# A change to a kernel

A Trainium2 kernel in raw Bass. Each change is traced through the code before it is run; then its result is given, and at the end why.

## The inputs

From the reference program:

~~~python
kernel_name = 'mk_adaln_ffn_d2_seqx_r4_fc2c5a'
~~~

The reference program's inputs, by name, type and shape:

~~~text
x: float32 [128, 64, 256]
cond_1024: float32 [128, 256]
L0_cond_W: float32 [256, 512]
L0_cond_b: float32 [256]
L0_cond_alpha: float32 [256]
L0_ffn_clip_x: float32 [1]
L0_ffn_clip_down: float32 [1]
L0_ffn_w_gate: float32 [704, 256]
L0_ffn_w_up: float32 [704, 256]
L0_ffn_w_down: float32 [256, 704]
L1_cond_w_q: float32 [256, 256]
L1_cond_b_q: float32 [256]
L1_cond_w_k: float32 [256, 256]
L1_cond_b_k: float32 [256]
L1_cond_w_v: float32 [256, 256]
L1_cond_b_v: float32 [256]
L1_cond_w_o: float32 [256, 256]
L1_cond_b_o: float32 [256]
L1_cond_w_f1: float32 [256, 1024]
L1_cond_b_f1: float32 [1024]
L1_cond_w_f2: float32 [1024, 256]
L1_cond_b_f2: float32 [256]
L1_cond_w_ada: float32 [256, 1536]
L1_cond_b_ada: float32 [1536]
L1_ffn_weight: float32 [256, 256]
L1_ffn_bias: float32 [256]
~~~

## The kernel

This version passes the check below. Parts that the changes do not touch are left out, as marked.

~~~python
import math
from contextlib import ExitStack
import numpy as np
import concourse.bass as bass
from concourse import mybir
F32 = mybir.dt.float32
BF16 = mybir.dt.bfloat16
I32 = mybir.dt.int32
F8 = mybir.dt.float8e4
ALU = mybir.AluOpType
ACT = mybir.ActivationFunctionType
AX = mybir.AxisListType
P = 128
B, T, D = 128, 64, 256
C = D // P
ROWS = B * T
INNER = 704
IC = -(-INNER // P)
FF = 1024
FC = FF // P
HEADS, HD = 16, 16
PAIRS = HEADS // 2
NG = 16
GR = ROWS // NG
GT = GR // P
# ... lines 26 to 31 stand in the diff
EPS = 1e-7
MAX_TANH = float(np.float32(1.0 - 1e-5))
CLIP = math.atanh(MAX_TANH)
# ... lines 35 to 37 left out
def _beta(a, b):
    return math.exp(math.lgamma(a) + math.lgamma(b) - math.lgamma(a + b))
TO_HEADS = _beta(HD / 2, 0.5) / _beta(D / 2, 0.5)
# ... lines 41 to 45 left out
ADA_ROWS = (2, 5, 3, 4, 0, 1)
# ... lines 47 to 52 left out
    def wait(self, back=0):
# ... lines 54 to 61 left out
    def sb(self, name, shape, dt=F32):
        return self.ctx.enter_context(self.nc.sbuf_tensor(self.prefix + name, shape, dt))
# ... lines 64 to 72 left out
def recurrence(nc, dr, k):
    U = 8
    H = U // 2
    KEEP = 3 + PAIRS // 2 + 8
    DH = INNER // 2
    ctx = ExitStack()
    with ctx:
# ... lines 80 to 146 left out
        def _(sp):
            def load(half, at):
                sp.dma_start(xrow[:, half * H:(half + 1) * H, :], dr["x"][:, at:at + H, :]).then_inc(x_loaded[half], 16)
# ... lines 150 to 162 left out
            for q in range(PAIRS // 2):
                r = slice(q * 2 * HD, (q + 1) * 2 * HD)
                sp.dma_start(k["wo"][r, :, :], dr["L1_cond_w_o"].rearrange("(q c r) n -> q r c n", q=PAIRS // 2, c=C)[q]).then_inc(loaded["keep"], 16)
            with nc.allow_non_contiguous_dma(reason="vectors of a few hundred values, once"):
# ... lines 167 to 172 left out
            for n in range(T // H):
                half = n % 2
                if (n + 2) * H < T:
                    sp.wait_ge(x_turned, (n + 1) * H)
                    load(half, (n + 2) * H)
                for c in range(C):
                    sp.wait_ge(h_ready[c], (n + 1) * H + 1)
                sp.dma_start(k["hs"][:, n:n + 1, :, :].rearrange("p g c r -> p (g c r)"),
                             hring[:, :, half * H:(half + 1) * H, :].rearrange("p c t b -> p c (t b)")).then_inc(h_stored[half], 16)
                if n == 9:
                    sp.wait_ge(dcol_ready, 1)
                    with nc.allow_non_contiguous_dma(reason="256 values, once"):
# ... lines 185 to 190 left out
            for half in range(2):
                sp.wait_ge(h_stored[half], 16 * (T // U))
        @block.tensor
        def _(pe):
            pe.wait_ge(ident_ready, 2)
            pe.wait_ge(loaded["w0"], 16)
            for half in range(2):
                for ic in range(2 * half, 2 * half + 2):
                    for oc in range(C):
                        at = (ic - 2 * half) * D + oc * P
                        last = nc.tensor.transpose(gsum[0][half][:, at:at + P], w0[:, oc, ic * P:(ic + 1) * P], k["ident"][:, :])
                last.then_inc(first_turned, 1)
            pe.wait_ge(loaded["cond"], 16)
            for cc in range(C):
                last = nc.tensor.transpose(gsum[1][0][:, cc * P:(cc + 1) * P], cond[:, cc * P:(cc + 1) * P], k["ident"][:, :])
# ... lines 206 to 220 left out
            def transpose(t):
                if t % H == 0:
                    pe.wait_ge(x_loaded[(t % U) // H], (t // U + 1) * 16)
                if t >= 2:
                    pe.wait_ge(xt_ready, t - 1)
                for c in range(C):
                    last = nc.tensor.transpose(xps[t % 2][:, c * P:(c + 1) * P], xrow[:, t % U, c * P:(c + 1) * P], k["ident"][:, :])
                last.then_inc(x_turned, 1)
# ... lines 229 to 236 left out
            def turn_down(half):
                pe.wait_ge(wdq_ready, 2 * C)
                pe.wait_ge(w_kept, 4 + 2 * (half + 1))
                for j in range(3 * half, 3 * half + 3):
                    n = min(P, INNER - j * P)
                    for rc in range(C):
                        at = (j % 3) * D + rc * P
# ... lines 244 to 250 left out
                        last = nc.tensor.transpose(turned[0][:, cc * D + rc * P:cc * D + (rc + 1) * P], wmq[:, rc, cc * P:(cc + 1) * P], k["ident"][:, :])
# ... lines 252 to 289 left out
        def _(pool):
            pool.memset(k["ident"][:, :], 0.0).then_inc(ident_ready, 1)
# ... lines 292 to 332 left out
        def _(dve):
# ... lines 334 to 421 left out
            for half in range(2):
                dve.wait_ge(first_turned, half + 1)
                nc.vector.tensor_copy(k["w0t"][:, 2 * half:2 * half + 2, :], gsum[0][half][:, :].rearrange("p (c n) -> p c n", c=2)).then_inc(w0t_ready, 1)
# ... lines 425 to 454 left out
            for c in range(C):
                dve.wait_ge(h_ready[c], T + 1)
            nc.vector.tensor_reduce(out=hmax[:, 0:1], in_=hring[:, :, U - 1, :], axis=AX.XY, op=ALU.max,
                                    apply_absolute_value=True).then_inc(max_step, 1)
            dve.wait_ge(max_step, T)
            nc.vector.tensor_tensor(k["rmax"][:, 0:1], k["rmax"][:, 0:1], hmax[:, 0:1], ALU.max).then_inc(fold_step, 1)
            dve.wait_ge(fold_step, T // U + 5)
# ... lines 462 to 476 left out
def hidden(nc, dr, k):
    ctx = ExitStack()
    with ctx:
# ... lines 480 to 521 left out
        def hidden_done(eng, n):
            g, j = n // IC, n % IC
            if j in BY_POOL:
                eng.wait_ge(pool_hid, g * len(BY_POOL) + BY_POOL.index(j) + 1)
# ... lines 526 to 530 left out
        def _(sp):
            def load_bias(n):
                at = ADA_ROWS[n]
                sp.dma_start(bada[:, n % 2, :], dr["L1_cond_b_ada"].rearrange("(a n) -> a n", a=1).broadcast_to([P, 6 * D])[:, at * D:(at + 1) * D]).then_inc(bada_loaded[n % 2], 16)
# ... lines 535 to 577 left out
        def _(pe):
            pe.wait_ge(wide_ready, 1)
            nc.tensor.transpose(pg[0][:, 0:P], wide[:, :], k["ident"][:, :]).then_inc(turned, 1)
            pe.wait_ge(scale_ready, 1)
            for g in range(NG):
                pe.wait_ge(xq_ready, g + 1)
                for j in range(IC):
                    n = g * IC + j
                    if n >= NB:
                        if (n - NB) % IC in BY_POOL:
                            pe.wait_ge(up_ready, (n - NB) // IC * len(BY_POOL) + BY_POOL.index((n - NB) % IC) + 1)
# ... lines 589 to 605 left out
            nc.tensor.transpose(pg[0][:, 0:P], wide[:, :], k["ident"][:, :]).then_inc(turned, 1)
        @block.scalar
        def _(act):
            nc.scalar.activation(k["csig"][:, :], k["clips"][:, :], ACT.Sigmoid).then_inc(sig, 1)
            nc.scalar.preload_act_table(ACT.Silu)
            def round_to(g):
                if g >= 2:
                    act.wait_ge(xq_ready, g - 1)
                nc.scalar.activation(rounded[:, g % 2, :, :], k["hs"][:, g, :, :], ACT.Copy,
                                     bias=ROUND, scale=k["xinv"][:, 0:1]).then_inc(rounded_ready, 1)
# ... lines 616 to 624 left out
            for g in range(NG):
                for j in range(IC):
# ... lines 627 to 630 left out
                    nc.scalar.activation(silu[:, n % 4, :], pg[n % NB][:, :], ACT.Silu, scale=k["wxscale"][:, j:j + 1]).then_inc(silu_ready, 1)
                    if j in BY_POOL:
                        if g >= 1:
                            act.wait_ge(pool_hid, (g - 1) * len(BY_POOL) + BY_POOL.index(j) + 1)
                        nc.scalar.activation(up[:, BY_POOL.index(j), :], pu[n % NB][:, :], ACT.Copy,
                                             scale=k["wxscale"][:, IC + j:IC + j + 1]).then_inc(up_ready, 1)
# ... lines 637 to 639 left out
        def _(dve):
            c = Chain(dve, dve_step)
            def everywhere(n, src):
                c.do(nc.vector.tensor_reduce(out=col[:, 0:1], in_=src, axis=AX.X, op=ALU.max))
                spread_column(nc, wide[:, :], k["ident"][:, :], col[:, 0:1]).then_inc(wide_ready, 1)
# ... lines 645 to 695 left out
def ffn(nc, dr, k):
    ctx = ExitStack()
    with ctx:
# ... lines 699 to 714 left out
        pt = pmt[:, D:2 * D]
# ... lines 716 to 783 left out
        def _(pe):
# ... lines 785 to 788 left out
                    last = nc.tensor.transpose(pmt[:, D + rc * P:D + (rc + 1) * P], f1[:, f % 2, rc, :], k["ident"][:, :])
# ... lines 790 to 800 left out
            for n in range(NG):
                pe.wait_ge(floor_ready, n + 1)
                pe.wait_ge(whole_ready, 2 * (n + 1))
                for half in range(2):
                    at = 2 * n + half
                    if at >= 4:
                        pe.wait_ge(down_read, at - 3)
                    for r in range(2):
                        rows = slice((2 * half + r) * P, (2 * half + r + 1) * P)
# ... lines 810 to 822 left out
            pe.wait_ge(aggr, T)
            for v in range(2):
                for h in range(2):
                    last = nc.tensor.matmul(pmt[h * T:(h + 1) * T, v * T:(v + 1) * T], mvt[:, :, v], k["ident"][:, :].rearrange("p (m h) -> p h m", h=2)[:, h, :],
                                            start=True, stop=True)
            last.then_inc(mv_turned, 1)
        @block.scalar
        def _(act):
            def pair(n, q):
                return place[order[n]][:, 2 * q:2 * q + 2, :]
            def level(n, q):
                if q == 0 and order[n] in SPILLED:
                    act.wait_ge(hid_loaded[SPILLED.index(order[n])], 16)
                nc.scalar.activation(pair(n, q), pair(n, q), ACT.Copy, bias=ROUND, scale=k["hinv"][:, 0:1]).then_inc(level_ready, 1)
# ... lines 837 to 841 left out
            for n in range(NG + 1):
# ... lines 843 to 852 left out
                if 4 <= n < FC + 4:
# ... lines 854 to 857 left out
                    nc.scalar.activation(ff[:, (n - 4) % 3, D:2 * D], pt, ACT.Copy).then_inc(f1t_ready, 1)
                if n == FC + 7:
# ... lines 860 to 863 left out
                    for v in range(2):
                        nc.scalar.activation(k["bg"][0:1, v * D:(v + 1) * D], pb[0:1, v * D:(v + 1) * D], ACT.Copy, scale=float(v + 1)).then_inc(w12_kept, 1)
        @block.gpsimd
        def _(pool):
# ... lines 868 to 873 left out
            def add_x(n, half):
                pool.wait_ge(down_read, 2 * n + half + 1)
# ... lines 876 to 879 left out
                pool.tensor_tensor(xout[:, n % 2, 2 * half:2 * half + 2, :], scaled[:, half, :, :],
                                   xin[:, n % 2, 2 * half:2 * half + 2, :], ALU.add).then_inc(xout_ready, 1)
# ... lines 882 to 888 left out
        def _(dve):
# ... lines 890 to 902 left out
            def scale_rows(n, half):
                dve.wait_ge(down_ready, 2 * n + half + 1)
                if n >= 1:
                    dve.wait_ge(xout_ready, 2 * (n - 1) + half + 1)
# ... lines 907 to 947 left out
class NormScales:
# ... lines 949 to 964 left out
    def scalar_root(self, act):
# ... lines 966 to 969 left out
        c.add(nc.scalar.activation(v["r"], v["lv"], ACT.Exp, scale=-0.5))
# ... lines 971 to 994 left out
    def vector_scale(self, dve):
# ... lines 996 to 998 left out
        c.do(nc.vector.scalar_tensor_tensor(t["at"], t["lw"], 0.5, t["d"], ALU.mult, ALU.mult))
        c.do(nc.vector.tensor_tensor(t["s"], t["at"], t["rn"], ALU.mult))
# ... lines 1001 to 1003 left out
    def vector_norm(self, dve):
        nc, k, t = self.nc, self.k, self.v
        mean, scale, shift = k["mv"][:, self.cols, 0], k["ln"][:, self.cols, 0], k["ln"][:, self.cols, 1]
        c = Chain(dve, self.sem("ln_dve"), 15)
        dve.wait_ge(self.sem("ln_act"), 6)
        c.do(nc.vector.tensor_tensor(scale, t["s"], t["r"], ALU.mult))
        nc.vector.scalar_tensor_tensor(shift, mean, -1.0, scale, ALU.mult, ALU.mult).then_inc(self.sem("ln"), 1)
# ... lines 1011 to 1013 left out
def gate_rows(ap, g, half):
    return ap[bass.ds(g * GB, GB), :].rearrange("(j h) d -> h j d", h=2)[half:half + 1, :, :].broadcast_to([T, GT, D])
# ... lines 1016 to 1043 left out
        self.S = {n: t[:, :] for n, t in self.sc.items()}
# ... lines 1045 to 1054 left out
class MlpOnPool:
# ... lines 1056 to 1058 left out
        pool, S, s = self.pool, self.z.S, self.s
# ... lines 1060 to 1064 left out
        pool, S, s = self.pool, self.z.S, self.s
# ... lines 1066 to 1070 left out
        pool, S, s = self.pool, self.z.S, self.s
# ... lines 1072 to 1079 left out
        pool, S, s, sq = self.pool, self.z.S, self.s, self.k["sq"]
# ... lines 1081 to 1091 left out
        pool, S, s, sq = self.pool, self.z.S, self.s, self.k["sq"]
# ... lines 1093 to 1110 left out
        pool, S, s = self.pool, self.z.S, self.s
# ... lines 1112 to 1122 left out
    def quotients(self, g):
# ... lines 1124 to 1127 left out
        elif self.t:
            pool.wait_ge(self.t["qkt_ready"], NG * 2 * C)
        pool.tensor_tensor(self.blocks(z.q0), self.blocks(z.x2), self.spread(z.brec), ALU.mult, saturate=False).then_inc(s["v_ready"], 1)
    def products(self, g):
        pool, z, s = self.pool, self.z, self.s
        if g + 2 < NG:
            pool.wait_ge(s["xa_ready"], (g + 3) * GT)
        pool.wait_ge(s["v_ready"], g + 1)
# ... lines 1136 to 1142 stand in the diff
        self.nc, self.pe, self.k, self.z, self.s, self.t = nc, pe, k, z, s, t
    def turn_u(self, g):
# ... lines 1145 to 1150 left out
        for c in range(C):
            for j in range(GT):
                last = nc.tensor.transpose(z.fT[:, c * GR + j * P:c * GR + (j + 1) * P], z.u[g % 2][:, j, c * P:(c + 1) * P], k["ident"][:, :])
        last.then_inc(s["utp_ready"], 1)
    def wide(self, g):
        nc, pe, k, z, s = self.nc, self.pe, self.k, self.z, self.s
# ... lines 1157 to 1163 stand in the diff
                pe.wait_ge(s["y2_ready"], (g - 1) * GT + j + 1)
            nc.tensor.matmul(z.fW[:, j, :], z.first[:, :], z.parts[:, 0:2 * D], start=True, stop=False)
# ... lines 1166 to 1170 left out
    def turn_xd(self, g):
# ... lines 1172 to 1177 left out
        for c in range(C):
            for j in range(GT):
                last = nc.tensor.transpose(z.fM[:, c * GR + j * P:c * GR + (j + 1) * P], z.xd[:, j, c * P:(c + 1) * P], k["ident"][:, :])
# ... lines 1181 to 1190 left out
class MlpOnScalar:
    def __init__(self, nc, act, k, z, s, t):
        self.nc, self.act, self.k, self.z, self.s, self.t = nc, act, k, z, s, t
    def norms_u(self, g):
        nc, act, z, s, S = self.nc, self.act, self.z, self.s, self.z.S
# ... lines 1196 to 1205 left out
        c.add(nc.scalar.activation(S["ru"], S["lu"], ACT.Exp, scale=-0.5))
    def root_quad(self, g):
        nc, act, s, S = self.nc, self.act, self.s, self.z.S
# ... lines 1209 to 1213 left out
        c.add(nc.scalar.activation(S["rq"], S["lq"], ACT.Exp, scale=-0.5))
    def norms_y(self, g):
        nc, act, z, s, S = self.nc, self.act, self.z, self.s, self.z.S
        if g == 0 and self.t:
            act.wait_ge(self.t["pv_ready"], NG * GB)
# ... lines 1219 to 1228 left out
        c.add(nc.scalar.activation(S["ry"], S["ly"], ACT.Exp, scale=-0.5))
# ... lines 1230 to 1238 left out
    def tanh_parts(self, g):
        nc, act, z, s, S = self.nc, self.act, self.z, self.s, self.z.S
# ... lines 1241 to 1246 left out
        c.add(nc.scalar.activation(S["rn"], S["la"], ACT.Exp, scale=-0.5))
        c.do(nc.scalar.activation(S["n"], S["la"], ACT.Exp, scale=0.5))
        c.do(nc.scalar.activation(S["e"], S["n"], ACT.Exp, scale=-2.0))
        c.do(nc.scalar.activation(S["l1"], S["e"], ACT.Ln, bias=z.ones[:, 0:1]))
        c.add(nc.scalar.activation(S["inv"], S["l1"], ACT.Exp, scale=-1.0))
    def inverse(self, g):
        nc, act, s, S = self.nc, self.act, self.s, self.z.S
# ... lines 1254 to 1259 left out
        c.add(nc.scalar.activation(S["iden"], S["ld"], ACT.Exp, scale=-1.0))
    def scaled_u(self, g):
        nc, act, z, s = self.nc, self.act, self.z, self.s
        act.wait_ge(s["su_ready"], g + 1)
        for j in range(GT):
            nc.scalar.activation(z.u[g % 2][:, j, :], z.u[g % 2][:, j, :], ACT.Copy, scale=z.sc["su"][:, j:j + 1]).then_inc(s["us_ready"], 1)
    def turned_u(self, g):
        nc, act, z, s = self.nc, self.act, self.z, self.s
        act.wait_ge(s["utp_ready"], g + 1)
        if g >= 1:
            act.wait_ge(s["w_ready"], g * GT)
        elif self.t:
            act.wait_ge(self.t["qkv_ready"], NG * GT)
        for c in range(C):
            nc.scalar.activation(z.ut[:, c, :], z.fT[:, c * GR:(c + 1) * GR], ACT.Copy).then_inc(s["ut_ready"], 1)
    def scaled_a(self, g):
# ... lines 1276 to 1278 left out
        for j in range(GT):
            nc.scalar.activation(z.a[g % 2][:, j, :], z.a[g % 2][:, j, :], ACT.Copy, scale=z.sc["B"][:, j:j + 1]).then_inc(s["ab_ready"], 1)
    def turned_xd(self, g):
        nc, act, z, s = self.nc, self.act, self.z, self.s
        act.wait_ge(s["xdp_ready"], g + 1)
# ... lines 1284 to 1290 stand in the diff
    def __init__(self, nc, dve, k, z, s, t):
        self.nc, self.dve, self.k, self.z, self.s, self.t = nc, dve, k, z, s, t
    def flat(self, x):
# ... lines 1294 to 1314 left out
    def quads(self, g):
        nc, dve, k, z, s, S = self.nc, self.dve, self.k, self.z, self.s, self.z.S
        for j in range(GT):
# ... lines 1318 to 1322 left out
            nc.vector.tensor_tensor_reduce(out=z.junk[4], in0=z.fW[:, j, D:2 * D], in1=z.u[g % 2][:, j, :], scale=1.0, scalar=0.0,
# ... lines 1324 to 1328 left out
    def outer(self, g):
        nc, dve, k, z, s, S = self.nc, self.dve, self.k, self.z, self.s, self.z.S
# ... lines 1331 to 1338 left out
        elif self.t:
            dve.wait_ge(self.t["qk_ready"], NG * GT)
# ... lines 1341 to 1351 left out
    def gate_sums(self, g):
        nc, dve, z, s = self.nc, self.dve, self.z, self.s
        dve.wait_ge(s["a_ready"], g + 1)
        for j in range(GT):
# ... lines 1356 to 1359 left out
            nc.vector.tensor_tensor_reduce(out=z.junk[3], in0=z.a[g % 2][:, j, :], in1=z.x1_row(g, j), scale=2.0, scalar=0.0,
# ... lines 1361 to 1384 left out
    def result(self, g):
        nc, dve, z, s = self.nc, self.dve, self.z, self.s
        for h in range(2):
            dve.wait_ge(s["mx_ready"], 2 * g + h + 1)
            if h == 0:
                dve.wait_ge(s["xin_loaded"], (g + 1) * 16)
# ... lines 1391 to 1397 stand in the diff
        nc, dve, k, z, s, t = self.nc, self.dve, self.k, self.z, self.s, self.t
        if g == 0 and self.t:
# ... lines 1400 to 1418 left out
def attention_mlp(nc, dr, k, out):
    ctx = ExitStack()
    with ctx:
        m = Mem(nc, ctx, "t_")
        QKV = 3 * D
        VW = 2 * HD + 1
# ... lines 1425 to 1432 left out
        qk = m.sb("qk", [P, GT, 2 * D])
        qt = m.sb("qt", [P, C, GR])
# ... lines 1435 to 1441 stand in the diff
        yo = m.sb("yo", [P, GT, D])
        a = m.sb("a", [P, GT, D])
# ... lines 1444 to 1453 left out
        sb = m.sb("sb", [P, 3 * GT])
# ... lines 1455 to 1458 left out
        S = {n: t[:, :] for n, t in sc.items()}
        fA = m.ps("fA", [P, 1024])
        fB = m.ps("fB", [P, 1024])
        bank = m.ps("bk", [P, GT, 512])
        bk = [bank[:, i, :] for i in range(GT)]
        names = ("xf_loaded", "xb_loaded", "gb_loaded", "sc_loaded", "sh_loaded", "qbd_loaded", "pool_start", "const_ready", "pool_tail", "act_tail", "act_u", "act_y",
                 "xhat_ready", "um_ready", "u_ready", "xt_ready", "ut_ready", "un_ready", "su_ready", "qkv_ready",
                 "y_ready", "ysq_ready", "hs_ready", "tot_ready", "lnh_ready", "rn_ready", "sb_ready", "fac_ready", "qk_ready",
                 "vbd_ready", "qkt_ready", "qts_ready", "kpar_ready", "score_ready", "exp_ready", "pv_ready", "rden_ready",
# ... lines 1468 to 1473 left out
        def rows4(flat, at):
            return flat[:, at:at + GT * D].rearrange("p (j d) -> p j d", d=D)
        flat_o = o[:, :, :].rearrange("p e d -> p (e d)")
        flat_ot = ot[:, :, :, :].rearrange("p c e t -> p (c e t)")
        flat_xf = xf[:, :, :].rearrange("p j d -> p (j d)")
        flat_y = y[:, :, :].rearrange("p j w -> p (j w)")
# ... lines 1480 to 1485 stand in the diff
        z = MlpTiles(k, u=(u[:, :, :], xf[:, :, :]), a=(rows4(flat_y, GT * D), rows4(flat_y, 2 * GT * D)), scb=scb[:, :, :], shb=shb[:, :, :],
                     gb=rows4(flat_ysq, 0), ut=ut[:, :, :], y2=rows4(flat_y, 0), x2=rows4(flat_qt, 0), q0=flat_qk[:, 0:GT * D // 4].bitcast(F8).rearrange("p (j d) -> p j d", d=D),
# ... lines 1488 to 1492 left out
                     sc={n: m.sb("z_" + n, [P, GT]) for n in MLP_SMALL}, fT=fA, fW=bank, fM=fB)
# ... lines 1494 to 1500 left out
        def once(stage, g):
            if 0 <= g < NG and (stage.__func__, g) not in issued:
                issued.add((stage.__func__, g))
                stage(g)
# ... lines 1505 to 1512 left out
        def by_batch(x):
            return x.rearrange("p (b t) -> p b t", t=T)
        @block.sync
        def _(sp):
            def load(g):
                sp.dma_start(xf[:, :, :], row_group(k["x_dram"], g)).then_inc(s["xf_loaded"], 16)
            def batch_rows(dst, part, g, loaded):
                for h in range(2):
                    sp.dma_start(dst[h * T:(h + 1) * T, :, :], gate_rows(k["g_dram"][ADA_ROWS.index(part)], g, h)).then_inc(s[loaded], 16)
# ... lines 1522 to 1531 left out
            def second_rows(dst, part, g, loaded):
                for h in range(2):
                    sp.dma_start(dst[h * T:(h + 1) * T, :, :], gate_rows(k["g_dram"][ADA_ROWS.index(part)], g, h)).then_inc(zs[loaded], 16)
# ... lines 1535 to 1549 left out
            for i in range(NG + 1):
                head, front, mid, tail = stages(i)
# ... lines 1552 to 1554 left out
                if mid:
# ... lines 1556 to 1565 left out
                if mid:
# ... lines 1567 to 1569 left out
                if front:
                    sp.wait_ge(s["qts_ready"], (i + 1) * C)
                    if i == 0:
                        sp.wait_ge(s["zero_ready"], 1)
# ... lines 1574 to 1580 stand in the diff
                    second_gate(i - 1)
                if 2 <= i + 1 < NG:
# ... lines 1583 to 1589 left out
        def _(pool):
# ... lines 1591 to 1653 left out
            for t in (vbd[:, :, :, :, :], qbd[:, :, :, :]):
                start.do(pool.memset(t, 0.0))
            start.do(pool.memset(vbd[0:T, :, :, :, 2 * HD].rearrange("p j h (q c) -> p (j h) q c", c=2)[:, :, :, 0], 1.0))
            pool.memset(vbd[T:2 * T, :, :, :, 2 * HD].rearrange("p j h (q c) -> p (j h) q c", c=2)[:, :, :, 1], 1.0).then_inc(s["zero_ready"], 1)
            pool.wait_ge(s["zero_ready"], 1)
            for i in range(NG + 1):
                head, front, mid, tail = stages(i)
                if head:
# ... lines 1662 to 1664 left out
                if head:
# ... lines 1666 to 1668 left out
                if front:
                    pool.wait_ge(s["fac_ready"], i + 1)
                    if i >= 1:
                        pool.wait_ge(s["qkt_ready"], i * 2 * C)
                    for j in range(GT):
                        pool.tensor_tensor(qk[:, j, :].rearrange("p (h d) -> p h d", d=HD), y[:, j, 0:2 * D].rearrange("p (h d) -> p h d", d=HD),
                                           fac[:, 3 * j:3 * j + 2, :].rearrange("p q h -> p (q h)").unsqueeze(2).broadcast_to([P, 2 * HEADS, HD]),
                                           ALU.mult).then_inc(s["qk_ready"], 1)
                if i == NG:
                    once(second.clip_u, 0)
                if head:
                    clip_u(i + 1)
                if mid:
# ... lines 1682 to 1687 left out
            for i in range(NG + 4):
                once(second.scaled_norms, i - 2)
                once(second.products, i - 4)
# ... lines 1691 to 1700 left out
        def _(pe):
            second = MlpOnTensor(nc, pe, k, z, zs, s)
            def turn_x(g):
# ... lines 1704 to 1706 left out
                for c in range(C):
                    for j in range(GT):
                        last = nc.tensor.transpose(fA[:, c * GR + j * P:c * GR + (j + 1) * P], u[:, j, c * P:(c + 1) * P], k["ident"][:, :])
# ... lines 1710 to 1724 stand in the diff
                    if e == 0:
# ... lines 1726 to 1734 stand in the diff
                    if j == 0:
                        pe.wait_ge(s["ut_ready"], (i + 1) * C)
                    if j == 1 and i >= 2:
                        pe.wait_ge(s["yo_ready"], (i - 1) * C)
                    if j >= 2:
                        pe.wait_ge(s["y_ready"], i * GT + (j - 1))
                    dst = (fA, fB)[j % 2]
                    for w0, w1 in ((0, 512), (512, QKV)):
                        for c in range(C):
# ... lines 1744 to 1770 stand in the diff
                    if front:
                        pe.wait_ge(s["y_ready"], (i + 1) * GT)
                    for e in range(GB):
                        if e % 4 == 0:
                            pe.wait_ge(s["o_ready"], 2 * ((i - 1) * GB + e + 4))
                        last = nc.tensor.transpose(fB[:, e * P:(e + 1) * P], o[:, e, :], k["ident"][:, :])
# ... lines 1777 to 1784 stand in the diff
                        for c in range(C):
                            last = nc.tensor.matmul(fB[:, j * D:(j + 1) * D], ot[:, c, 2 * j:2 * j + 2, :].rearrange("p e t -> p (e t)"), k["wo"][:, c, :],
# ... lines 1787 to 1793 left out
            for i in range(NG + 5):
# ... lines 1795 to 1797 left out
                once(second.turn_u, i)
        @block.scalar
        def _(act):
# ... lines 1801 to 1812 left out
            def turned_u(g):
                act.wait_ge(s["xt_ready"], g + 1)
                if g >= 1:
                    act.wait_ge(s["qkv_ready"], g * GT)
                for c in range(C):
                    nc.scalar.activation(ut[:, c, :], fA[:, c * GR:(c + 1) * GR], ACT.Copy).then_inc(s["ut_ready"], 1)
            def norms_u(g):
# ... lines 1820 to 1824 left out
                c.add(nc.scalar.activation(S["ru"], S["lu"], ACT.Exp, scale=-0.5))
            def turn(i):
                head, front, mid, tail = stages(i)
                def square_y(j):
                    act.wait_ge(s["y_ready"], i * GT + (j + 1))
# ... lines 1830 to 1840 stand in the diff
                    for j in range(GT):
                        if j == 0:
                            act.wait_ge(s["a_ready"], g + 1)
# ... lines 1844 to 1848 left out
                def tanh_parts():
# ... lines 1850 to 1853 left out
                    c.add(nc.scalar.activation(S["rn"], S["la"], ACT.Exp, scale=-0.5))
                    c.do(nc.scalar.activation(S["n"], S["la"], ACT.Exp, scale=0.5))
                    c.do(nc.scalar.activation(S["e"], S["n"], ACT.Exp, scale=-2.0))
                    c.do(nc.scalar.activation(S["l1"], S["e"], ACT.Ln, bias=ones[:, 0:1]))
                    c.add(nc.scalar.activation(S["inv"], S["l1"], ACT.Exp, scale=-1.0))
                def inverse():
                    act.wait_ge(s["den_ready"], g + 1)
                    c.do(nc.scalar.activation(S["ld"], S["den"], ACT.Ln))
                    c.add(nc.scalar.activation(S["iden"], S["ld"], ACT.Exp, scale=-1.0))
                def scaled_a():
                    act.wait_ge(s["mob_ready"], g + 1)
                    for j in range(GT):
                        nc.scalar.activation(x1_row(g, j), a[:, j, :], ACT.Copy, scale=sc["B"][:, j:j + 1]).then_inc(s["ab_ready"], 1)
# ... lines 1867 to 1874 stand in the diff
                        once(second.norms_u, 0)
                    if i == NG and e == 5:
# ... lines 1877 to 1889 left out
                    if front and e == 4:
                        act.wait_ge(s["tot_ready"], i + 1)
                        nc.scalar.activation(rnh[:, :], hsum[:, :], ACT.Ln, bias=eps2[:, 0:1]).then_inc(s["lnh_ready"], 1)
                        act.wait_ge(s["lnh_ready"], i + 1)
# ... lines 1894 to 1908 stand in the diff
                        for par in range(2):
                            nc.scalar.activation(kpar[:, cc, :, par, :], by_batch(bk[C + cc][:, :]), ACT.Copy,
                                                 scale=k["mask"][:, par:par + 1]).then_inc(s["kpar_ready"], 1)
                if head:
                    squares_u(i + 1)
                if mid:
# ... lines 1915 to 1919 left out
                if head:
                    norms_u(i + 1)
                if mid:
# ... lines 1923 to 1927 left out
                    cy.add(nc.scalar.activation(S["ry"], S["ly"], ACT.Exp, scale=-0.5))
            turned_u(0)
# ... lines 1930 to 1934 left out
            for i in range(NG + 5):
# ... lines 1936 to 1948 left out
                once(second.turned_u, i - 1)
# ... lines 1950 to 1959 left out
        def _(dve):
# ... lines 1961 to 1971 left out
            def turn(i):
                head, front, mid, tail = stages(i)
                def gated():
# ... lines 1975 to 1981 left out
                    for j in range(GT):
                        if i >= 3 or j:
                            dve.wait_ge(s["xa_ready"], (i - 2) * GT + j)
                        nc.vector.tensor_tensor_reduce(out=junk4[:, :], in0=a[:, j, :], in1=xb[:, j, :], scale=1.0, scalar=0.0,
                                                       op0=ALU.mult, op1=ALU.add, accum_out=sc["xa"][:, j:j + 1]).then_inc(s["xa_ready"], 1)
                def product(j):
                    dst = (fA, fB)[j % 2]
                    if j == 0:
                        dve.wait_ge(s["su_ready"], i + 1)
                        if mid:
# ... lines 1992 to 1994 left out
                def head_norms(j):
                    dve.wait_ge(s["ysq_ready"], i * GT + (j + 1))
                    nc.vector.tensor_reduce(out=hsum[:, j * 3 * HEADS:(j + 1) * 3 * HEADS], in_=ysq[:, j % 2, :].rearrange("p (h d) -> p h d", d=HD),
                                            axis=AX.X, op=ALU.add).then_inc(s["hs_ready"], 1)
                def output(e):
                    ps = bk[2 + e % 2][:, 0:PAIRS * VW].rearrange("p (q c w) -> p q c w", c=2, w=VW)
                    dve.wait_ge(s["pv_ready"], (i - 1) * GB + e + 1)
                    nc.vector.reciprocal(rden[:, e % 2, :, :], ps[:, :, :, 2 * HD]).then_inc(s["rden_ready"], 1)
                    dve.wait_ge(s["rden_ready"], (i - 1) * GB + e + 1)
                    for c in range(2):
                        r = slice(c * T, (c + 1) * T)
                        nc.vector.tensor_tensor(o[r, e, :].rearrange("p (q a d) -> p q a d", a=2, d=HD),
                                                ps[r, :, c, 0:2 * HD].rearrange("p q (a d) -> p q a d", a=2),
                                                rden[r, e % 2, :, :].unsqueeze(3).broadcast_to([T, PAIRS // 2, 2, HD]), ALU.mult).then_inc(s["o_ready"], 1)
# ... lines 2009 to 2023 left out
                if front:
# ... lines 2025 to 2031 left out
                if front:
                    product(1)
                    head_norms(0)
                if mid:
# ... lines 2036 to 2038 left out
                if front:
                    product(2)
                    head_norms(1)
                if head:
                    modulate(i + 1)
                if mid:
                    output(1)
                if front:
                    product(3)
                    head_norms(2)
                if mid:
                    output(2)
                if front:
# ... lines 2052 to 2054 left out
                if mid:
# ... lines 2056 to 2058 left out
                if front:
# ... lines 2060 to 2064 left out
                if mid:
# ... lines 2066 to 2069 left out
                if mid:
# ... lines 2071 to 2078 left out
                if front:
                    for c in range(C):
                        dve.wait_ge(s["qkt_ready"], i * (2 * C) + (c + 1))
                        if i >= 1 and c == 0:
                            dve.wait_ge(s["qbd_loaded"], i * (4 * 16))
                        nc.vector.tensor_copy(qt[:, c, :], bk[c][:, :]).then_inc(s["qts_ready"], 1)
                    for a_ in range(2):
                        for h in range(2):
                            r, w = slice(h * T, (h + 1) * T), slice(a_ * T, (a_ + 1) * T)
                            if a_ == 0 and h == 0:
# ... lines 2089 to 2091 left out
                                if mid:
                                    dve.wait_ge(s["pv_ready"], i * GB)
# ... lines 2094 to 2199 left out
~~~

## The check

Each version is built for the chip and then run in the instruction-level simulator with its race detector on. The run must end, and the outputs must be finite and agree with the reference within bounds. A version can fail by a data race, a semaphore race, a deadlock, NaN or inf, wrong values, a read of memory that it has not written, or a refusal by the build. The simulator fills memory that was never written with NaN and refuses most reads of bytes that still belong to an earlier tile.

## Change 1, to the kernel above

~~~diff
--- before.py
+++ after.py
@@ -26,6 +26,7 @@
 GB = GR // T
 BLK = 32
 NBLK = D // BLK
+EPAIRS = GB // 2
 QMAX = 127.0
 ROUND = 1.5 * 2.0 ** 23
 GRID_ROUND = 1.5 * 2.0 ** 20
@@ -1136,7 +1137,7 @@
         if g >= 1:
             pool.wait_ge(s["xdp_ready"], g)
         elif self.t:
-            pool.wait_ge(self.t["score_ready"], NG * GB)
+            pool.wait_ge(self.t["score_ready"], NG * EPAIRS)
         pool.tensor_tensor(self.blocks(z.xd), self.blocks(z.q0), self.spread(z.bmax), ALU.mult).then_inc(s["xd_ready"], 1)
 class MlpOnTensor:
     def __init__(self, nc, pe, k, z, s, t):
@@ -1157,7 +1158,7 @@
         if g == 0:
             pe.wait_ge(s["split"], 8)
         if g == 0 and self.t:
-            pe.wait_ge(self.t["exp_ready"], NG * GB)
+            pe.wait_ge(self.t["exp_ready"], NG * EPAIRS)
             pe.wait_ge(self.t["o_ready"], 2 * NG * GB)
         for j in range(GT):
             if g >= 1:
@@ -1284,7 +1285,7 @@
         if g >= 1:
             act.wait_ge(s["mx_ready"], 2 * g)
         elif self.t:
-            act.wait_ge(self.t["score_ready"], NG * GB)
+            act.wait_ge(self.t["score_ready"], NG * EPAIRS)
         for c in range(C):
             nc.scalar.activation(z.xdt[:, c, :], z.fM[:, c * GR:(c + 1) * GR], ACT.Copy).then_inc(s["xdt_ready"], 1)
 class MlpOnVector:
@@ -1391,7 +1392,7 @@
                 if g >= 1:
                     dve.wait_ge(s["stored"], g * 16)
                 elif self.t:
-                    dve.wait_ge(self.t["score_ready"], NG * GB)
+                    dve.wait_ge(self.t["score_ready"], NG * EPAIRS)
             nc.vector.tensor_tensor(z.res[:, 2 * h:2 * h + 2, :], z.fM[:, h * 512:(h + 1) * 512].rearrange("p (j d) -> p j d", j=2),
                                     z.xin[:, 2 * h:2 * h + 2, :], ALU.add).then_inc(s["res_ready"], 1)
     def norm(self, g):
@@ -1435,7 +1436,7 @@
         qbd = m.sb("qbd", [P, C, 4, GR])
         kpar = m.sb("kpar", [P, C, GB, 2, T])
         vbd = m.sb("vbd", [P, GT, 2, PAIRS, VW])
-        pt = m.sb("pt", [P, 2, 2 * D])
+        ptile = m.sb("pt", [P, 4 * D])
         rden = m.sb("rden", [P, 2, PAIRS // 2, 2])
         o = m.sb("o", [P, GB, P])
         ot = m.sb("ot", [P, C, GB, T])
@@ -1480,6 +1481,7 @@
         flat_ysq = ysq[:, :, :].rearrange("p j w -> p (j w)")
         flat_qk = qk[:, :, :].rearrange("p j w -> p (j w)")
         flat_qt = qt[:, :, :].rearrange("p c r -> p (c r)")
+        pt = (ptile[:, :], flat_qt)
         flat_qbd = qbd[:, :, :, :].rearrange("p c q r -> p (c q r)")
         flat_kpar = kpar[:, :, :, :, :].rearrange("p c e a t -> p (c e a t)")
         flat_vbd = vbd[:, :, :, :, :].rearrange("p j h q w -> p (j h q w)")
@@ -1574,7 +1576,7 @@
                     for p in range(4):
                         r = slice(32 * p, 32 * p + 32)
                         sp.dma_start(qbd[r, :, p, :], qt[r, :, :]).then_inc(s["qbd_loaded"], 16)
-            sp.wait_ge(s["score_ready"], NG * GB)
+            sp.wait_ge(s["score_ready"], NG * EPAIRS)
             sp.dma_start(z.xin, row_group(k["x_dram"], 0)).then_inc(zs["xin_loaded"], 16)
             for i in range(NG + 5):
                 if 1 <= i - 1 < NG:
@@ -1710,15 +1712,16 @@
                 last.then_inc(s["xt_ready"], 1)
             def turn(i):
                 head, front, mid, tail = stages(i)
-                def scores(e):
-                    if e == 0:
+                def scores(n):
+                    if n == 0:
                         pe.wait_ge(s["qbd_loaded"], i * (4 * 16))
                         pe.wait_ge(s["kpar_ready"], i * (2 * C))
-                    if e >= 2:
-                        pe.wait_ge(s["exp_ready"], (i - 1) * GB + (e - 1))
-                    for c in range(C):
-                        last = nc.tensor.matmul(bk[e % 2][:, c * 4 * T:(c + 1) * 4 * T], kpar[:, c, e, :, :].rearrange("p a t -> p (a t)"),
-                                                qbd[:, c, :, e * T:(e + 1) * T], start=True, stop=True)
+                    else:
+                        pe.wait_ge(s["exp_ready"], (i - 1) * EPAIRS + n)
+                    for e in (2 * n, 2 * n + 1):
+                        for c in range(C):
+                            last = nc.tensor.matmul(bk[e % 2][:, c * 4 * T:(c + 1) * 4 * T], kpar[:, c, e, :, :].rearrange("p a t -> p (a t)"),
+                                                    qbd[:, c, :, e * T:(e + 1) * T], start=True, stop=True)
                     last.then_inc(s["score_ready"], 1)
                 def values(e):
                     j, h = e // 2, e % 2
@@ -1726,9 +1729,10 @@
                         pe.wait_ge(s["vbd_ready"], i * 4)
                     if e >= 2:
                         pe.wait_ge(s["o_ready"], 2 * ((i - 1) * GB + e - 1))
-                    pe.wait_ge(s["exp_ready"], (i - 1) * GB + (e + 1))
+                    pe.wait_ge(s["exp_ready"], (i - 1) * EPAIRS + (e // 2 + 1))
                     for p in range(0, PAIRS, 2):
-                        last = nc.tensor.matmul(bk[2 + e % 2][:, p * VW:(p + 2) * VW], pt[:, e % 2, p * T:(p + 2) * T],
+                        at = e % 2 * PAIRS * T + p * T
+                        last = nc.tensor.matmul(bk[2 + e % 2][:, p * VW:(p + 2) * VW], pt[e // 2 % 2][:, at:at + 2 * T],
                                                 vbd[:, j, h, p:p + 2, :].rearrange("p c w -> p (c w)"), start=True, stop=True)
                     last.then_inc(s["pv_ready"], 1)
                 def products(j):
@@ -1744,27 +1748,31 @@
                             last = nc.tensor.matmul(dst[:, w0:w1], ut[:, c, j * P:(j + 1) * P], k["wqkv"][:, c, w0:w1],
                                                     start=(c == 0), stop=(c == C - 1))
                     last.then_inc(s["qkv_ready"], 1)
-                def turn_qk(b):
-                    for j in range(GT):
-                        last = nc.tensor.transpose(bk[b][:, j * P:(j + 1) * P], qk[:, j, b * P:(b + 1) * P], k["ident"][:, :])
-                    last.then_inc(s["qkt_ready"], 1)
                 if front:
                     products(0)
-                for e in range(GB + 1):
-                    if i == NG and e == 7:
-                        once(second.turn_u, 0)
-                    if mid and e < GB:
-                        scores(e)
-                    if mid and e >= 1:
-                        values(e - 1)
-                    if front and e < GT - 1:
-                        products(e + 1)
+                if mid:
+                    scores(0)
                 if front:
-                    pe.wait_ge(s["qk_ready"], (i + 1) * GT)
-                    if mid:
-                        pe.wait_ge(s["exp_ready"], i * GB)
-                    for b in range(C):
-                        turn_qk(b)
+                    products(1)
+                if mid:
+                    values(0)
+                    values(1)
+                if front:
+                    products(2)
+                if mid:
+                    scores(1)
+                if front:
+                    products(3)
+                if mid:
+                    for n in range(2, EPAIRS):
+                        scores(n)
+                        values(2 * n - 2)
+                        values(2 * n - 1)
+                if i == NG:
+                    once(second.turn_u, 0)
+                if mid:
+                    values(GB - 2)
+                    values(GB - 1)
                 if head:
                     turn_x(i + 1)
                 if mid:
@@ -1777,8 +1785,16 @@
                         if e % 4 == 3:
                             last.then_inc(s["otp_ready"], 1)
                 if front:
-                    for b in range(C, 2 * C):
-                        turn_qk(b)
+                    if mid:
+                        pe.wait_ge(s["exp_ready"], i * EPAIRS)
+                    for half in range(2):
+                        for j in range(GT):
+                            if half == 0:
+                                pe.wait_ge(s["qk_ready"], i * GT + j + 1)
+                            for b in (2 * half, 2 * half + 1):
+                                last = nc.tensor.transpose(bk[b][:, j * P:(j + 1) * P], qk[:, j, b * P:(b + 1) * P], k["ident"][:, :])
+                                if j == GT - 1:
+                                    last.then_inc(s["qkt_ready"], 1)
                 if mid:
                     pe.wait_ge(s["ot_ready"], i * C)
                     for j in range(GT):
@@ -1830,11 +1846,11 @@
                     if i >= 1 or j >= 2:
                         act.wait_ge(s["hs_ready"], i * GT + (j - 1))
                     nc.scalar.activation(ysq[:, j % 2, :], y[:, j, :], ACT.Square).then_inc(s["ysq_ready"], 1)
-                def exponentials(e):
-                    act.wait_ge(s["score_ready"], (i - 1) * GB + (e + 1))
-                    if e >= 2:
-                        act.wait_ge(s["pv_ready"], (i - 1) * GB + (e - 1))
-                    nc.scalar.activation(pt[:, e % 2, :], bk[e % 2][:, :], ACT.Exp, scale=1.0 / math.sqrt(HD)).then_inc(s["exp_ready"], 1)
+                def exponentials(n):
+                    act.wait_ge(s["score_ready"], (i - 1) * EPAIRS + (n + 1))
+                    if n >= 2:
+                        act.wait_ge(s["pv_ready"], (i - 1) * GB + 2 * (n - 1))
+                    nc.scalar.activation(pt[n % 2], bank[:, 0:2, :].rearrange("p r n -> p (r n)"), ACT.Exp, scale=1.0 / math.sqrt(HD)).then_inc(s["exp_ready"], 1)
                 g = i - 2
                 c = Chain(act, s["act_tail"], 8 * g)
                 def norms_a():
@@ -1867,8 +1883,8 @@
                 if i == NG + 1:
                     return {"norms_a": norms_a, "tanh_parts": tanh_parts, "inverse": inverse, "scaled_a": scaled_a}
                 for e in range(GB):
-                    if mid:
-                        exponentials(e)
+                    if mid and e in (0, 2, 3, 5):
+                        exponentials((0, 2, 3, 5).index(e))
                     if front and e < GT:
                         square_y(e)
                     if i == NG and e == 3:
@@ -1894,15 +1910,15 @@
                         nc.scalar.activation(rnh[:, :], rnh[:, :], ACT.Exp, scale=-0.5).then_inc(s["rn_ready"], 1)
                     if tail and i <= NG and e == 6:
                         scaled_a()
+                if head:
+                    turned_u(i + 1)
+                if i == NG:
+                    once(second.turned_u, 0)
                 if mid:
                     for cc in range(C):
                         act.wait_ge(s["otp_ready"], (i - 1) * C + (cc + 1))
                         nc.scalar.activation(ot[:, :, 4 * cc:4 * cc + 4, :].rearrange("p c e t -> p e c t"),
                                              fB[:, cc * GR:(cc + 1) * GR].rearrange("p (e c t) -> p e c t", c=C, t=T), ACT.Copy).then_inc(s["ot_ready"], 1)
-                if head:
-                    turned_u(i + 1)
-                if i == NG:
-                    once(second.turned_u, 0)
                 if front:
                     for cc in range(C):
                         act.wait_ge(s["qkt_ready"], i * (2 * C) + (C + cc + 1))
~~~

### Trace

1. The hunks in order:
 - `EPAIRS = GB // 2` = 4.
 - Four waits in the Mlp classes (`products`, `wide`, `turned_xd`, `result`) go from `NG * GB` to `NG * EPAIRS` on `score_ready`/`exp_ready`.
 - `pt` [P,2,512] becomes `ptile` [P,1024] plus `pt = (ptile[:, :], flat_qt)`, so the second slot is `qt`.
 - The SP wait before `z.xin` is rescaled.
 - `scores(n)` fills bk[0] and bk[1] per pair, and `values` indexes the new `pt`.
 - PE order is unrolled; `turn_qk` goes, and the q transposes move behind the `o` transposes with per-j `qk_ready` waits.
 - `exponentials(n)` reads two banks at once, issued at e = 0, 2, 3, 5.
 - `turned_u` moves ahead of the `ot` copies on ACT.

2. Totals. Mid turns are i = 1..16. Each increments `score_ready` and `exp_ready` four times, giving 64 = `NG * EPAIRS`. The printed waits on these two all use the new scale: `i * EPAIRS`, `(i - 1) * EPAIRS + n`, `(e // 2 + 1)`. `pv_ready` stays at 8 a turn and `o_ready` at 16.

3. Shapes. `bank[:, 0:2, :]` is 1024 fp32 over two 2 KiB banks; both `pt` entries are [P,1024] fp32. The Trainium skill's errata page says one instruction may read several PSUM banks, and its ScalarE limit for PSUM is 4K free elements. Bank r lands at column 512r. In `values`, `at = e % 2 * 512 + p * 64` with width 128: for e=5, p=6, pt[0] columns 896:1024. Correct, and in bounds. SBUF use is unchanged, as `ptile` has the 1024 columns of the old `pt`.

4. Does `exponentials(1)` overwrite `qt` while the qbd DMA still reads it? In turn i, `scores(0)` waits `qbd_loaded` i*64, meaning all four DMAs of each of the i groups so far. `exponentials(1)` waits `score_ready` (i-1)*4+2, set by `scores(1)` later on PE. The DMA reads have ended, so no overlap there.

5. Does DVE write `qt` in turn i while `values(6)`, `values(7)` still read pt[1]? The copy waits `qkt_ready` i*4+1, raised by a transpose issued after `values(GB - 1)` on PE, and the Trainium skill's TensorE page has matmuls finish in program order. `output` also waits `pv_ready` per batch on DVE. Nothing reads the old probabilities after that copy.

6. Slot reuse within a turn. n=2 rewrites pt[0] after `pv_ready` (i-1)*8+2, so values 0 and 1 are finished. n=3 waits +4, so values 2 and 3 are finished. n=0 in the next turn needs `scores(0)`, which PE issues after the last turn's values.

7. Banks 0 and 1. `scores(n)`, n≥1, waits n exponentials of this turn: both banks have been read. For n=0, the DVE copies out of banks 0 and 1 precede `qts_ready`, the DMA, then `qbd_loaded`. The moved transposes wait `exp_ready` i*4 before writing them.
 Banks 2 and 3: `values(e)`, e≥2, waits outputs through e-2; e=0,1 follow `kpar_ready`, meaning ACT has read them. The half-1 transposes follow the `o` transposes, whose last wait is `o_ready` 2*((i-1)*8+8), so DVE has read both banks.

8. q/k counts. Half 0 increments `qkt_ready` at j=3 for b=0 then b=1, half 1 for b=2 then b=3. DVE waits +1, +2 and ACT +3, +4, matching the banks each reads. `qk_ready` i*4+j+1 matches one increment per j on Pool, and `transpose` reads only that j.

9. Can the interleave deadlock? Middle turn i=5, counting within the turn.
 - PE: products0, scores0, products1, values0/1 (need exp(0)).
 - products2 needs y 1, scores1 needs exp(0), products3 needs y 2.
 - ACT: exp(0), square_y(0), square_y(1), then exp(1) needs scores1.
 - square_y(2) needs y 3; DVE reaches product(2) with qkv 3 given and at most output(0) ahead, whose pv is set.
 - exp(2) needs scores2 and pv 2; scores2 needs exp(1).
 - values2 needs output(0), values3 output(1); DVE's head_norms(1) in between needs square_y(1), already done.
 - square_y(3) needs product(3), past output(1), which needs pv 2.
 - At e=4 ACT waits `tot_ready`. values 4 and 5 need no exponential after exp(2), so PE can reach pv 6 with exp(3) unissued. The older order had pv 5 at most there, so DVE has no less.
 - exp(3) needs scores3 and pv 4; both come before values 4 on PE.
 No cycle in the printed lines.

10. The end of the turn. `turn_x` precedes the `o` transposes on PE, so ACT's earlier `turned_u` finds `xt_ready` without needing `ot`. PE's wo matmuls wait `ot_ready`, and no transpose ahead of them needs ACT's `ot` copies of this turn. Pool's qk work waits `qkt_ready` of the previous turn only, so `clip_u` behind it is reachable.

11. Removed wait: `turn_x` always followed `qk_ready` (i+1)*GT. Could it now overwrite fA before DVE's product(2) reads it? For i≥1, `values(7)` waits for output(5), later on DVE than product(2). For i=0 no values exist; the guard is in the left-out lines of `turn_x`, so no fault can be drawn from there.

12. i = NG. `turn_u(0)` sits after values 5 and before values 6; formerly it was before scores(7) and values(6), with pv 6 equally reachable. exp(3) at e=5 needs scores3, before `turn_u`. ACT does not stall behind it.

13. `z.x2` also lies on `flat_qt`, now read by values(6), values(7) of turn 16. Its writer is left out; the names suggest it derives from `y2`, hence from `wide(0)`, which PE issues after those values and which waits `o_ready` 2*NG*GB. Hidden uses of the old `pt` cannot be judged.

14. Weighing: no printed line gives a race or cycle. The riskiest new access is the exponential into `flat_qt`, closed by `pe.wait_ge(s["qbd_loaded"], i * (4 * 16))` before it and `qkt_ready` after it. What remains is the left-out guard in `turn_x` at i=0 and the `x2` writer. The forecast is a pass.

Verdict before the run: it passes the check (chance of passing: 80 in 100).

### Result

The version passed the check. It also gave the right result on a Trainium2 chip.

## Why change 1 passed

A near version failed with a data race:

~~~text
PsumBankConflict: PSUM bank conflict (core 0): Activation READ(t_bk) and the earlier PE WRITE(t_bk) both use PSUM bank 4, partitions 0-31, and nothing orders them: the earlier instruction is PE instruction #1580 and engine Activation is only synchronized with PE instructions through #1573.
Prior Instruction I-8464 :  PE Matmult out=[dt.float32@t_bk_set+384:[[2048, 128], [1, 128]]] in=[dt.float32@t_qbd_set+2112:[[4096, 64], [512, 2], [1, 64]], dt.float32@t_kpar_set+1152:[[2048, 64], [1, 128]]] start_tensor_calc=True stop_tensor_calc=True tile_size=(64, 128) tile_position=(0, 0) 
[cut]
~~~

From that version to this one (the hunks that bear on the fault; 14 others are left out):

~~~diff
--- before.py
+++ after.py
@@ -1711,16 +1713,14 @@
             def turn(i):
                 head, front, mid, tail = stages(i)
-                def scores(e):
-                    if e == 0:
+                def scores(n):
+                    if n == 0:
                         pe.wait_ge(s["qbd_loaded"], i * (4 * 16))
                         pe.wait_ge(s["kpar_ready"], i * (2 * C))
-                    if e >= 2:
-                        pe.wait_ge(s["exp_ready"], (i - 1) * GB + (e - 1))
-                    for c in range(C):
-                        for r in range(2):
-                            rows = slice(r * T, (r + 1) * T)
-                            at = (2 * (e % 2) + c) * 2 * T
-                            last = nc.tensor.matmul(bk[r][:, at:at + 2 * T], kpar[rows, c, e, :, :].rearrange("p a t -> p (a t)"),
-                                                    qbd[rows, c, 2 * r:2 * r + 2, e * T:(e + 1) * T], start=True, stop=True)
+                    else:
+                        pe.wait_ge(s["exp_ready"], (i - 1) * EPAIRS + n)
+                    for e in (2 * n, 2 * n + 1):
+                        for c in range(C):
+                            last = nc.tensor.matmul(bk[e % 2][:, c * 4 * T:(c + 1) * 4 * T], kpar[:, c, e, :, :].rearrange("p a t -> p (a t)"),
+                                                    qbd[:, c, :, e * T:(e + 1) * T], start=True, stop=True)
                     last.then_inc(s["score_ready"], 1)
                 def values(e):
@@ -1835,9 +1847,9 @@
                         act.wait_ge(s["hs_ready"], i * GT + (j - 1))
                     nc.scalar.activation(ysq[:, j % 2, :], y[:, j, :], ACT.Square).then_inc(s["ysq_ready"], 1)
-                def exponentials(e):
-                    act.wait_ge(s["score_ready"], (i - 1) * GB + (e + 1))
-                    if e >= 2:
-                        act.wait_ge(s["pv_ready"], (i - 1) * GB + (e - 1))
-                    nc.scalar.activation(pt[:, e % 2, :].rearrange("p (r n) -> p r n", r=2), bank[:, 0:2, (e % 2) * 4 * T:(e % 2 + 1) * 4 * T], ACT.Exp, scale=1.0 / math.sqrt(HD)).then_inc(s["exp_ready"], 1)
+                def exponentials(n):
+                    act.wait_ge(s["score_ready"], (i - 1) * EPAIRS + (n + 1))
+                    if n >= 2:
+                        act.wait_ge(s["pv_ready"], (i - 1) * GB + 2 * (n - 1))
+                    nc.scalar.activation(pt[n % 2], bank[:, 0:2, :].rearrange("p r n -> p (r n)"), ACT.Exp, scale=1.0 / math.sqrt(HD)).then_inc(s["exp_ready"], 1)
                 g = i - 2
                 c = Chain(act, s["act_tail"], 8 * g)
~~~

The place most easily broken is the hand-over of bk[0] and bk[1] between TensorE and ScalarE. Here one exponential reads both whole banks, `bank[:, 0:2, :]`, after `scores(n)` has written them for batches 2n and 2n+1. The next pair waits `pe.wait_ge(s["exp_ready"], (i - 1) * EPAIRS + n)` under a plain `else`, so n=1 already waits for the first exponential.

The near version split each batch over both banks by column halves, `at = (2 * (e % 2) + c) * 2 * T`, yet kept `if e >= 2`, so batch 1 had no such wait. Its message shows this. Output +384 gives e%2=1, c=1; `t_qbd` +2112 = 2048+64 and `t_kpar` +1152 = 1024+128 both give c=1, e=1. That matmul writes columns 384:512 of bk[0]. fA and fB take two banks each, so bk[0] is bank 4. The colliding read is likely `exponentials(0)` on columns 0:256; its id is cut off.

The rule is in the message and in the Trainium skill's PSUM page: two engines must be ordered per bank and quadrant, disjoint columns included. The kernel before change 1 kept batch e in bk[e % 2] alone, so its `if e >= 2` was enough.

The trace in hindsight. The forecast was right. Step 7 decided it: each `scores(n)` from n=1 waits for n exponentials, so both banks have been read. One false step: step 10 says Pool's qk work waits "`qkt_ready` of the previous turn only"; it also waits `fac_ready` i + 1. The likely chain from `rn_ready` to `fac_ready` is unprinted, but `rn_ready` comes at e == 4, ahead of exp(3) at e = 5. Step 9's place for output(0), step 11's guard at i=0 and step 13's `x2` writer rested on left-out lines; the pass settles these doubts for the checker, and the chip gave the right result. Step 14 ranked the write into `flat_qt` as riskiest, whereas the near version broke at the banks of step 7.

To carry over. When a change regroups which batches share a PSUM bank, recheck the first trip's wait per bank and quadrant: a two-slot guard such as `if e >= 2` holds by itself only while the slots share no bank and quadrant.
